# A change to a kernel

A Trainium2 kernel in Tile for eight cores. Each change is traced through the code before it is run; then its result is given, and at the end why.

## The inputs

From the reference program:

~~~python
kernel_name = 'mk_macaron_d2_jaxref_r8_792da3'
~~~

The reference program's inputs, by name, type and shape, before any split over the cores:

~~~text
L0_attn_x: bfloat16 [1, 2048, 128]
L0_attn_wq: bfloat16 [128, 128]
L0_attn_wk: bfloat16 [128, 128]
L0_attn_wv: bfloat16 [128, 128]
L0_attn_wo: bfloat16 [128, 128]
L0_attn_bo: bfloat16 [128]
L0_ffn_Wr: bfloat16 [8, 128]
L0_ffn_W1: bfloat16 [8, 128, 512]
L0_ffn_b1: bfloat16 [8, 512]
L0_ffn_Wo: bfloat16 [512, 128]
L0_ffn_bo: bfloat16 [128]
L0_ffn_gamma: bfloat16 [128]
L0_ffn_beta: bfloat16 [128]
L1_attn_W: bfloat16 [384, 128]
L1_attn_b: bfloat16 [384]
L1_ffn_W1: bfloat16 [512, 128]
L1_ffn_b1: bfloat16 [512]
L1_ffn_W2: bfloat16 [128, 512]
L1_ffn_b2: bfloat16 [128]
~~~

## The kernel

This version passes the check below.

~~~python
import concourse.bass as bass
import concourse.tile as tile
from concourse import mybir
from concourse.kernels.custom_comms.mesh import (
    tile_mesh_allgather_device,
    tile_mesh_alltoall_device,
)
F32 = mybir.dt.float32
F16 = mybir.dt.float16
BF16 = mybir.dt.bfloat16
AX = mybir.AxisListType.X
OP = mybir.AluOpType
ACT = mybir.ActivationFunctionType
GROUPS = [list(range(8))]
D = 128
SCALE = 8.0**-0.5
BIG = -1.0e30
def input_shard_spec():
    col8 = (None, ("core_a", "core_b", "hbm"))
    return {"L0_attn_wq": col8, "L0_attn_wk": col8, "L0_attn_wv": col8}
def kernel(tc: tile.TileContext, ins: dict, outs: list) -> None:
    nc = tc.nc
    out = outs[0]
    pid = nc.sync.partition_id()
    from contextlib import ExitStack
    es = ExitStack()
    with es:
        const = es.enter_context(tc.sbuf_pool(name="const", bufs=1))
        work = es.enter_context(tc.sbuf_pool(name="work", bufs=2))
        ppool = es.enter_context(tc.sbuf_pool(name="ppool", bufs=8))
        ps_s = es.enter_context(tc.psum_pool(name="ps_s", bufs=3))
        ps_t = es.enter_context(tc.psum_pool(name="ps_t", bufs=3))
        ps_c = es.enter_context(tc.psum_pool(name="ps_c", bufs=1))
        ps_m = es.enter_context(tc.psum_pool(name="ps_m", bufs=1))
        xb = const.tile([128, 2, D], BF16, name="xb")
        xsrc = ins["L0_attn_x"][0].rearrange("(k r p) d -> r p k d", k=2, r=8, p=128)
        nc.sync.dma_start(out=xb[:], in_=xsrc[bass.ds(pid, 1)].rearrange("o p k d -> p (o k) d"))
        w1 = const.tile([128, 8, 512], BF16, name="w1")
        w1src = ins["L0_ffn_W1"][:].rearrange("e h i -> h e i")
        for q in range(4):
            eng = nc.sync if q % 2 == 0 else nc.scalar
            eng.dma_start(out=w1[:, 2 * q : 2 * q + 2, :], in_=w1src[:, 2 * q : 2 * q + 2, :])
        wr = const.tile([8, D], BF16, name="wr")
        nc.scalar.dma_start(out=wr[:], in_=ins["L0_ffn_Wr"][:, :])
        b1e = const.tile([8, 512], BF16, name="b1e")
        nc.scalar.dma_start(out=b1e[:], in_=ins["L0_ffn_b1"][:, :])
        woe = const.tile([128, 4, D], BF16, name="woe")
        nc.sync.dma_start(out=woe[:], in_=ins["L0_ffn_Wo"][:].rearrange("(b f) d -> f b d", f=128))
        rows = const.tile([1, 4 * D + 512], BF16, name="rows")
        nc.scalar.dma_start(out=rows[:, 0:D], in_=ins["L0_ffn_bo"][:].unsqueeze(0))
        nc.scalar.dma_start(out=rows[:, D : 2 * D], in_=ins["L0_attn_bo"][:].unsqueeze(0))
        nc.scalar.dma_start(out=rows[:, 2 * D : 3 * D], in_=ins["L1_ffn_b2"][:].unsqueeze(0))
        nc.scalar.dma_start(out=rows[:, 3 * D : 3 * D + 512], in_=ins["L1_ffn_b1"][:].unsqueeze(0))
        gb = const.tile([1, 2 * D], BF16, name="gb")
        nc.sync.dma_start(out=gb[:, 0:D], in_=ins["L0_ffn_gamma"][:].unsqueeze(0))
        nc.sync.dma_start(out=gb[:, D : 2 * D], in_=ins["L0_ffn_beta"][:].unsqueeze(0))
        wqkv = const.tile([128, 3, 16], BF16, name="wqkv")
        nc.sync.dma_start(out=wqkv[:, 0, :], in_=ins["L0_attn_wq"][:, :])
        nc.sync.dma_start(out=wqkv[:, 1, :], in_=ins["L0_attn_wk"][:, :])
        nc.sync.dma_start(out=wqkv[:, 2, :], in_=ins["L0_attn_wv"][:, :])
        wo = const.tile([128, D], BF16, name="wo")
        nc.sync.dma_start(out=wo[:], in_=ins["L0_attn_wo"][:, :])
        w3 = const.tile([16, 3, D], BF16, name="w3")
        w3src = ins["L1_attn_W"][:].rearrange("(i r o) c -> r o i c", i=3, r=8, o=16)
        nc.sync.dma_start(out=w3[:], in_=w3src[bass.ds(pid, 1)].rearrange("u o i c -> (u o) i c"))
        b3 = const.tile([16, 3], BF16, name="b3")
        b3src = ins["L1_attn_b"][:].rearrange("(i r o) -> r o i", i=3, r=8, o=16)
        nc.sync.dma_start(
            out=b3[:], in_=b3src[bass.ds(pid, 1)].rearrange("u o i -> (u o) i"),
            allow_slow_non_contiguous=True,
        )
        f1 = const.tile([128, 4, D], BF16, name="f1")
        nc.scalar.dma_start(out=f1[:], in_=ins["L1_ffn_W1"][:].rearrange("(b f) c -> f b c", f=128))
        f2 = const.tile([128, 512], BF16, name="f2")
        nc.scalar.dma_start(out=f2[:], in_=ins["L1_ffn_W2"][:, :])
        idb = const.tile([128, 128], BF16, name="idb")
        nc.gpsimd.memset(idb[:], 0.0)
        nc.gpsimd.affine_select(
            out=idb[:], in_=idb[:], compare_op=OP.not_equal, fill=1.0, base=0,
            pattern=[[-1, 128]], channel_multiplier=1,
        )
        id16 = const.tile([128, 128], F16, name="id16")
        nc.gpsimd.tensor_copy(out=id16[:], in_=idb[:])
        mask_ts = const.tile([128, 128], BF16, name="mask_ts")
        nc.gpsimd.memset(mask_ts[:], 0.0)
        nc.gpsimd.affine_select(
            out=mask_ts[:], in_=mask_ts[:], compare_op=OP.is_ge, fill=BIG, base=0,
            pattern=[[-1, 128]], channel_multiplier=1,
        )
        mask_st = const.tile([128, 128], BF16, name="mask_st")
        nc.gpsimd.memset(mask_st[:], 0.0)
        nc.gpsimd.affine_select(
            out=mask_st[:], in_=mask_st[:], compare_op=OP.is_ge, fill=BIG, base=0,
            pattern=[[1, 128]], channel_multiplier=-1,
        )
        ones = const.tile([128, 512], BF16, name="ones")
        nc.vector.memset(ones[:], 1.0)
        onesf = const.tile([128, 128], F32, name="onesf")
        nc.vector.memset(onesf[:], 1.0)
        floor8 = const.tile([128, 8], F32, name="floor8")
        nc.vector.memset(floor8[:], -3.0e38)
        mhalf = const.tile([128, 2], F32, name="mhalf")
        nc.vector.memset(mhalf[:], -0.5)
        x = const.tile([128, 2, D], F32, name="x")
        nc.vector.tensor_copy(out=x[:], in_=xb[:])
        def psum_m(name):
            return ps_m.tile([128, 512], F32, name=name, tag="m")
        def rstd_of(mv, n, eps):
            ve = work.tile([128, n], F32, name="ve", tag=f"ve{n}")
            nc.gpsimd.tensor_scalar(
                out=ve[:], in0=mv[:, :, 1], scalar1=eps, scalar2=None, op0=OP.add
            )
            rs = work.tile([128, n], F32, name="rs", tag=f"rs{n}")
            nc.gpsimd.tensor_tensor(out=rs[:], in0=ve[:], in1=mhalf[:, 0:n], op=OP.pow)
            return rs
        def stats(srcs, eps):
            n = len(srcs)
            st = work.tile([128, n, 6], F32, name="st", tag=f"st{n}")
            mv = work.tile([128, n, 2], F32, name="mv", tag=f"mv{n}")
            for i, s in enumerate(srcs):
                nc.vector.bn_stats(out=st[:, i, :], in_=s)
                nc.vector.bn_aggr(out=mv[:, i, :], in_=st[:, i, :])
            return mv, rstd_of(mv, n, eps)
        def layernorm16(ks):
            mv, rs = stats([x[:, k, :] for k in ks], 1e-5)
            xn = work.tile([128, len(ks), D], F16, name="xn", tag=f"xn{len(ks)}")
            for i, k in enumerate(ks):
                nc.vector.tensor_scalar(
                    out=xn[:, i, :], in0=x[:, k, :], scalar1=mv[:, i, 0:1],
                    scalar2=rs[:, i : i + 1], op0=OP.subtract, op1=OP.mult,
                )
            return xn
        def transpose16(xn, n):
            pt = ps_m.tile([128, n, 128], F16, name="pt", tag="m")
            for i in range(n):
                nc.tensor.transpose(pt[:, i, :], xn[:, i, :], id16[:])
            xt = work.tile([128, n, 128], F16, name="xt", tag=f"xt{n}")
            nc.vector.tensor_copy(out=xt[:], in_=pt[:])
            return xt
        pg = psum_m("pg")
        nc.tensor.matmul(pg[:, 0 : 2 * D], lhsT=ones[0:1, 0:128], rhs=gb[:], start=True, stop=True)
        gbB = const.tile([128, 2, D], F32, name="gbB")
        nc.vector.tensor_scalar(
            out=gbB[:], in0=pg[:, 0 : 2 * D].rearrange("p (a d) -> p a d", a=2),
            scalar1=0.5, scalar2=None, op0=OP.mult,
        )
        pw = ps_m.tile([128, 8], BF16, name="pw", tag="m")
        nc.tensor.transpose(pw[:], wr[:], idb[0:8, 0:8])
        wrT = const.tile([128, 8], BF16, name="wrT")
        nc.vector.tensor_copy(out=wrT[:], in_=pw[:])
        def moe(ks):
            n = len(ks)
            xn = layernorm16(ks)
            xt = transpose16(xn, n)
            pl = ps_m.tile([128, n, 8], F32, name="pl", tag="m")
            for i in range(n):
                nc.tensor.matmul(pl[:, i, :], lhsT=xt[:, i, :], rhs=wrT[:], start=True, stop=True)
            mask = work.tile([128, n, 8], F16, name="mask", tag=f"mask{n}")
            for i in range(n):
                pm = work.tile([128, 9], F32, name="pm")
                nc.gpsimd.memset(pm[:, 0:1], -3.0e38)
                nc.vector.tensor_tensor_scan(
                    out=pm[:, 1:9], data0=pl[:, i, :], data1=floor8[:], initial=-3.0e38,
                    op0=OP.max, op1=OP.max,
                )
                ge = work.tile([128, 9], F32, name="ge")
                nc.vector.tensor_scalar(
                    out=ge[:], in0=pm[:], scalar1=pm[:, 8:9], scalar2=None, op0=OP.is_ge
                )
                nc.vector.tensor_tensor(
                    out=mask[:, i, :], in0=ge[:, 1:9], in1=ge[:, 0:8], op=OP.subtract
                )
            pmt = ps_m.tile([8, n, 128], F16, name="pmt", tag="m")
            for i in range(n):
                nc.tensor.transpose(pmt[:, i, :], mask[:, i, :], id16[:])
            mT = work.tile([8, n, 128], F16, name="mT", tag=f"mT{n}")
            nc.scalar.copy(out=mT[:], in_=pmt[:])
            xm = work.tile([128, 8, n, 128], F16, name="xm", tag=f"xm{n}")
            for i in range(n):
                dg = work.tile([128, 8, 128], F16, name="dg")
                for e in range(8):
                    eng = nc.vector if e % 2 == 0 else nc.gpsimd
                    eng.tensor_scalar(
                        out=dg[:, e, :], in0=id16[:], scalar1=mask[:, i, e : e + 1],
                        scalar2=1.0, op0=OP.mult, op1=OP.mult,
                    )
                for half in range(2):
                    px = ps_t.tile([128, 512], F32, name="px", tag="t")
                    nc.tensor.matmul(
                        px[:], lhsT=xn[:, i, :],
                        rhs=dg[:, 4 * half : 4 * half + 4, :], start=True, stop=True,
                    )
                    dst = xm[:, 4 * half : 4 * half + 4, i, :]
                    src = px[:].rearrange("p (e t) -> p e t", e=4)
                    if half == 0:
                        nc.vector.tensor_copy(out=dst, in_=src)
                    else:
                        nc.scalar.copy(out=dst, in_=src)
            g = work.tile([128, 4, n, 128], F16, name="g", tag=f"g{n}")
            for f in range(0, 4):
                ph = ps_s.tile([128, n, 128], F32, name="ph", tag="s")
                for e in range(8):
                    nc.tensor.matmul(
                        ph[:], lhsT=w1[:, e, 128 * f : 128 * f + 128], rhs=xm[:, e, :, :],
                        start=e == 0, stop=False,
                    )
                nc.tensor.matmul(
                    ph[:], lhsT=b1e[:, 128 * f : 128 * f + 128], rhs=mT[:], start=False, stop=True
                )
                nc.scalar.activation(out=g[:, f, :, :], in_=ph[:], func=ACT.Gelu)
            py = ps_m.tile([128, n, D], F32, name="py", tag="m")
            for i in range(n):
                for f in range(4):
                    nc.tensor.matmul(
                        py[:, i, :], lhsT=g[:, f, i, :], rhs=woe[:, f, :], start=f == 0, stop=False
                    )
                nc.tensor.matmul(
                    py[:, i, :], lhsT=ones[0:1, 0:128], rhs=rows[:, 0:D], start=False, stop=False
                )
                nc.tensor.matmul(py[:, i, :], lhsT=xt[:, i, :], rhs=id16[:], start=False, stop=True)
            mv, rs = stats([py[:, i, :] for i in range(n)], 1e-12)
            for i, k in enumerate(ks):
                xbeta = work.tile([128, D], F32, name="xbeta")
                nc.gpsimd.tensor_tensor(out=xbeta[:], in0=x[:, k, :], in1=gbB[:, 1, :], op=OP.add)
                yg = work.tile([128, D], F32, name="yg")
                nc.vector.scalar_tensor_tensor(
                    out=yg[:], in0=py[:, i, :], scalar=mv[:, i, 0:1], in1=gbB[:, 0, :],
                    op0=OP.subtract, op1=OP.mult,
                )
                nc.vector.scalar_tensor_tensor(
                    out=x[:, k, :], in0=yg[:], scalar=rs[:, i : i + 1], in1=xbeta[:],
                    op0=OP.mult, op1=OP.add,
                )
        w1q = const.tile([128, 512], F16, name="w1q")
        w2q = const.tile([128, 4, D], F16, name="w2q")
        def quantize(src_flat, dst, name):
            s = work.tile([128, 1], F32, name="qs")
            nc.vector.tensor_reduce(out=s[:], in_=src_flat, axis=AX, op=OP.add, apply_absolute_value=True)
            pq = psum_m("pq")
            nc.tensor.matmul(pq[:, 0:1], lhsT=onesf[:], rhs=s[:], start=True, stop=True)
            thr = work.tile([128, 2], F32, name="thr")
            nc.vector.tensor_scalar(
                out=thr[:, 0:1], in0=pq[:, 0:1], scalar1=0.5 / 65536, scalar2=0.5e-5, op0=OP.mult, op1=OP.add
            )
            nc.vector.tensor_scalar(
                out=thr[:, 1:2], in0=thr[:, 0:1], scalar1=-1.0, scalar2=None, op0=OP.mult
            )
            lo = work.tile([128, 512], F16, name="qlo")
            nc.vector.tensor_scalar(out=lo[:], in0=src_flat, scalar1=thr[:, 1:2], scalar2=None, op0=OP.is_lt)
            qt = work.tile([128, 512], F16, name="qt")
            nc.vector.scalar_tensor_tensor(
                out=qt[:], in0=src_flat, scalar=thr[:, 0:1], in1=lo[:], op0=OP.is_gt, op1=OP.subtract
            )
            pt = ps_m.tile([128, 4, 128], F16, name="pqt", tag="m")
            for b in range(4):
                nc.tensor.transpose(pt[:, b, :], qt[:, 128 * b : 128 * b + 128], id16[:])
            nc.vector.tensor_copy(out=dst, in_=pt[:])
        def ffn(ks):
            n = len(ks)
            xn = layernorm16(ks)
            xt = transpose16(xn, n)
            h = work.tile([128, 4, n, 128], F16, name="h", tag=f"h{n}")
            for i in range(n):
                ph = ps_m.tile([128, 4, 128], F32, name="pf", tag="m")
                for f in range(4):
                    nc.tensor.matmul(
                        ph[:, f, :], lhsT=w1q[:, 128 * f : 128 * f + 128], rhs=xt[:, i, :], start=True, stop=False
                    )
                    nc.tensor.matmul(
                        ph[:, f, :], lhsT=rows[:, 3 * D + 128 * f : 3 * D + 128 * f + 128],
                        rhs=ones[0:1, 0:128], start=False, stop=True,
                    )
                nc.scalar.activation(out=h[:, :, i, :], in_=ph[:], func=ACT.Relu)
                po = ps_m.tile([128, D], F32, name="po", tag="m")
                for f in range(4):
                    nc.tensor.matmul(po[:], lhsT=h[:, f, i, :], rhs=w2q[:, f, :], start=f == 0, stop=False)
                nc.tensor.matmul(
                    po[:], lhsT=ones[0:1, 0:128], rhs=rows[:, 2 * D : 3 * D], start=False, stop=True
                )
                k = ks[i]
                nc.vector.scalar_tensor_tensor(
                    out=x[:, k, :], in0=po[:], scalar=0.5, in1=x[:, k, :], op0=OP.mult, op1=OP.add
                )
        class Attn:
            pass
        def make_attn(idx):
            a = Attn()
            a.idx = idx
            a.wq = const.tile([128, 128], BF16, name=f"wq{idx}")
            a.wk = const.tile([128, 128], BF16, name=f"wk{idx}")
            a.wv = const.tile([128, 16], BF16, name=f"wv{idx}")
            a.kb = const.tile([128, 1], F32, name=f"kb{idx}")
            a.qb = const.tile([128, 1], F32, name=f"qb{idx}")
            nc.gpsimd.memset(a.wq[:], 0.0)
            nc.gpsimd.memset(a.wk[:], 0.0)
            a.mneg = [const.tile([128, 128], F16, name=f"mneg{idx}_{j}") for j in range(16)]
            for j in range(16):
                nc.gpsimd.memset(a.mneg[j][:], 0.0)
            nc.gpsimd.memset(a.kb[:], 1.0)
            nc.gpsimd.affine_select(
                out=a.kb[:], in_=a.kb[:], compare_op=OP.is_equal, fill=0.0, base=-72,
                pattern=[[0, 1]], channel_multiplier=1,
            )
            t2 = const.tile([128, 1], F32, name=f"kbt{idx}")
            nc.gpsimd.memset(t2[:], 1.0)
            nc.gpsimd.affine_select(
                out=t2[:], in_=t2[:], compare_op=OP.is_equal, fill=0.0, base=-104,
                pattern=[[0, 1]], channel_multiplier=1,
            )
            nc.gpsimd.tensor_tensor(out=a.kb[:], in0=a.kb[:], in1=t2[:], op=OP.add)
            if idx == 0:
                nc.gpsimd.tensor_copy(
                    out=wview(a.wq), in_=wqkv[:, 0, :].rearrange("p (h d) -> p h d", h=2).unsqueeze(1).broadcast_to([128, 2, 2, 8])
                )
                nc.gpsimd.tensor_copy(
                    out=wview(a.wk), in_=wqkv[:, 1, :].rearrange("p (h d) -> p h d", h=2).unsqueeze(1).broadcast_to([128, 2, 2, 8])
                )
                nc.gpsimd.tensor_copy(out=a.wv[:], in_=wqkv[:, 2, :])
                a.bvB = None
            else:
                p3 = ps_m.tile([128, 3, 16], BF16, name="p3", tag="m")
                for i in range(3):
                    nc.tensor.transpose(p3[:, i, :], w3[:, i, :], idb[0:16, 0:16])
                for i, w in ((0, a.wq), (1, a.wk)):
                    nc.vector.tensor_copy(
                        out=wview(w), in_=p3[:, i, :].rearrange("p (h d) -> p h d", h=2).unsqueeze(1).broadcast_to([128, 2, 2, 8])
                    )
                nc.vector.tensor_copy(out=a.wv[:], in_=p3[:, 2, :])
                sel = const.tile([16, 128], BF16, name="sel")
                nc.gpsimd.memset(sel[:], 0.0)
                nc.gpsimd.tensor_copy(
                    out=wview(sel),
                    in_=idb[0:16, 0:16].rearrange("p (h d) -> p h d", h=2).unsqueeze(1).broadcast_to([16, 2, 2, 8]),
                )
                pb = psum_m("pb")
                nc.tensor.matmul(pb[:, 0:2], lhsT=sel[:], rhs=b3[:, 0:2], start=True, stop=True)
                nc.vector.tensor_copy(out=a.qb[:], in_=pb[:, 0:1])
                nc.vector.scalar_tensor_tensor(
                    out=a.kb[:], in0=pb[:, 1:2], scalar=SCALE, in1=a.kb[:], op0=OP.mult, op1=OP.add
                )
                dv = const.tile([16, 16], F32, name="dv")
                nc.vector.tensor_scalar(
                    out=dv[:], in0=idb[0:16, 0:16], scalar1=b3[:, 2:3], scalar2=None, op0=OP.mult
                )
                pv = psum_m("pvb")
                nc.tensor.matmul(pv[:, 0:16], lhsT=onesf[0:16, :], rhs=dv[:], start=True, stop=True)
                a.bvB = const.tile([128, 16], F32, name="bvB")
                nc.vector.tensor_copy(out=a.bvB[:], in_=pv[:, 0:16])
            a.k = [const.tile([128, 512], F16, name=f"k{idx}_{t}") for t in range(4)]
            a.qs = [const.tile([64, 512], F16, name=f"qs{idx}_{t}") for t in range(4)]
            a.qt = [const.tile([128, 512], F16, name=f"qt{idx}_{t}") for t in range(4)]
            a.v = [const.tile([128, 4, 2, 9], F16, name=f"v{idx}_{t}") for t in range(4)]
            for t in range(4):
                nc.gpsimd.memset(a.v[t][:], 1.0)
            a.xall = [const.tile([128, 8, 128], F16, name=f"xall{idx}_{k}") for k in range(2)]
            a.send = [const.tile([128, 8, 16], F16, name=f"send{idx}_{k}") for k in range(2)]
            a.recv = [const.tile([128, 8, 16], F16, name=f"recv{idx}_{k}") for k in range(2)]
            return a
        def wview(w):
            return w[:].rearrange("p (c h z) -> p c h z", c=2, h=2)[:, :, :, 0:8]
        def gather(a, k):
            xn = layernorm16([k])
            xt = transpose16(xn, 1)
            tile_mesh_allgather_device(
                tc, a.xall[k][:], xt[:, 0, :], "R p f -> S p R f", replica_groups=GROUPS
            )
        def project(a, T):
            xa = a.xall[T // 2][:, 4 * (T % 2) : 4 * (T % 2) + 4, :]
            pk = ps_m.tile([128, 512], F32, name="pk", tag="m")
            nc.tensor.matmul(pk[:], lhsT=a.wk[:], rhs=xa, start=True, stop=True)
            nc.scalar.activation(
                out=a.k[T][:], in_=pk[:], func=ACT.Identity, scale=SCALE, bias=a.kb[:, 0:1]
            )
            pq = ps_m.tile([128, 512], F32, name="pqq", tag="m")
            nc.tensor.matmul(pq[:], lhsT=a.wq[:], rhs=xa, start=True, stop=True)
            if a.bvB is None:
                nc.scalar.copy(out=a.qs[T][:], in_=pq[0:64, :])
            else:
                nc.scalar.activation(
                    out=a.qs[T][:], in_=pq[0:64, :], func=ACT.Identity, bias=a.qb[0:64, 0:1]
                )
            pv = ps_m.tile([128, 4, 2, 8], F32, name="pvv", tag="m")
            for b in range(4):
                nc.tensor.matmul(
                    pv[:, b, :, :], lhsT=xa[:, b, :], rhs=a.wv[:], start=True, stop=True
                )
            if a.bvB is None:
                nc.vector.tensor_copy(out=a.v[T][:, :, :, 0:8], in_=pv[:])
            else:
                nc.vector.tensor_tensor(
                    out=a.v[T][:, :, :, 0:8], in0=pv[:],
                    in1=a.bvB[:].rearrange("p (h d) -> p h d", h=2).unsqueeze(1).broadcast_to([128, 4, 2, 8]),
                    op=OP.add,
                )
        def maxes(a, T):
            for i in range(4):
                j = 4 * T + i
                nch = T + 1
                part = work.tile([128, 2, 4], F32, name="part")
                mdst = a.mneg[j][:].rearrange("p (g z) -> p g z", g=4)[:, 2:4, 8]
                for c in range(nch):
                    w = 512 if c < T else 128 * (i + 1)
                    for h in range(2):
                        p = ps_s.tile([128, 512], F32, name="psS", tag="s")
                        diag = c == T
                        nc.tensor.matmul(
                            p[:, 0:w], lhsT=a.qs[T][32 * h : 32 * h + 32, 128 * i : 128 * i + 128],
                            rhs=a.k[c][32 * h : 32 * h + 32, 0:w], start=True, stop=True,
                        )
                        if diag:
                            nc.tensor.matmul(
                                p[:, 128 * i : 128 * i + 128], lhsT=idb[:], rhs=mask_ts[:],
                                start=False, stop=True, skip_group_check=True,
                            )
                        if nch == 1:
                            nc.vector.tensor_reduce(
                                out=mdst[:, h : h + 1], in_=p[:, 0:w], axis=AX, op=OP.max, negate=True
                            )
                        else:
                            nc.vector.tensor_reduce(
                                out=part[:, h, c : c + 1], in_=p[:, 0:w], axis=AX, op=OP.max
                            )
                if nch > 1:
                    nc.vector.tensor_reduce(
                        out=mdst, in_=part[:, :, 0:nch], axis=AX, op=OP.max, negate=True
                    )
            xa = a.xall[T // 2][:, 4 * (T % 2) : 4 * (T % 2) + 4, :]
            pq = ps_m.tile([128, 512], F32, name="pq2", tag="m")
            nc.tensor.matmul(pq[:], lhsT=a.wq[:], rhs=xa, start=True, stop=True)
            for i in range(4):
                nc.tensor.matmul(
                    pq[:, 128 * i : 128 * i + 128], lhsT=a.mneg[4 * T + i][:], rhs=id16[:],
                    start=False, stop=True, skip_group_check=True,
                )
            if a.bvB is None:
                nc.scalar.copy(out=a.qt[T][64:128, :], in_=pq[64:128, :])
            else:
                nc.scalar.activation(
                    out=a.qt[T][64:128, :], in_=pq[64:128, :], func=ACT.Identity, bias=a.qb[64:128, 0:1]
                )
        zero16 = const.tile([128, 128], F16, name="zero16")
        nc.vector.memset(zero16[:], 0.0)
        def exps(a, T):
            ctx = ps_c.tile([128, 4, 2, 9], F32, name="ctx", tag="c")
            nc.tensor.matmul(
                ctx[:].rearrange("p a b c -> p (a b c)"), lhsT=zero16[:], rhs=ones[:, 0:72],
                start=True, stop=True, skip_group_check=True,
            )
            for b in range(4 * T + 4):
                i0 = max(0, b - 4 * T)
                off = 128 * i0
                for h in range(2):
                    lo = 64 + 32 * h
                    p = ps_t.tile([128, 512], F32, name="psT", tag="t")
                    diag = b >= 4 * T
                    nc.tensor.matmul(
                        p[:, off:512],
                        lhsT=a.k[b // 4][lo : lo + 32, 128 * (b % 4) : 128 * (b % 4) + 128],
                        rhs=a.qt[T][lo : lo + 32, off:512], start=True, stop=True,
                    )
                    if diag:
                        nc.tensor.matmul(
                            p[:, off : off + 128], lhsT=idb[:], rhs=mask_st[:],
                            start=False, stop=True, skip_group_check=True,
                        )
                    pt = ppool.tile([128, 512], F16, name="pexp", tag="pexp")
                    nc.scalar.activation(out=pt[:, off:512], in_=p[:, off:512], func=ACT.Exp)
                    for i in range(i0, 4):
                        nc.tensor.matmul(
                            ctx[:, i, h, :], lhsT=pt[:, 128 * i : 128 * i + 128],
                            rhs=a.v[b // 4][:, b % 4, h, :], start=False, stop=True,
                            skip_group_check=True,
                        )
            rc = work.tile([128, 4, 2], F32, name="rc")
            nc.vector.reciprocal(out=rc[:], in_=ctx[:, :, :, 8])
            dst = a.send[T // 2][:, 4 * (T % 2) : 4 * (T % 2) + 4, :].rearrange("p r (h d) -> p r h d", h=2)
            nc.vector.tensor_tensor(
                out=dst, in0=ctx[:, :, :, 0:8], in1=rc[:].unsqueeze(3).broadcast_to([128, 4, 2, 8]), op=OP.mult
            )
        def back(a, k):
            tile_mesh_alltoall_device(tc, a.recv[k][:], a.send[k][:], replica_groups=GROUPS)
            if a.idx == 0:
                ct = transpose16(a.recv[k][:].rearrange("p r c -> p (r c)").unsqueeze(1), 1)
                po = psum_m("pao")
                nc.tensor.matmul(po[:, 0:D], lhsT=ct[:, 0, :], rhs=wo[:], start=True, stop=False)
                nc.tensor.matmul(
                    po[:, 0:D], lhsT=ones[0:1, 0:128], rhs=rows[:, D : 2 * D], start=False, stop=True
                )
                nc.vector.tensor_tensor(out=x[:, k, :], in0=x[:, k, :], in1=po[:, 0:D], op=OP.add)
            else:
                nc.vector.tensor_tensor(
                    out=x[:, k, :], in0=x[:, k, :],
                    in1=a.recv[k][:].rearrange("p r c -> p (r c)"), op=OP.add,
                )
        a0 = make_attn(0)
        moe([0, 1])
        gather(a0, 0)
        gather(a0, 1)
        a1 = make_attn(1)
        quantize(f1[:].rearrange("p b c -> p (b c)"), w1q[:].rearrange("p (b f) -> p b f", b=4), "f1")
        quantize(f2[:], w2q[:], "f2")
        def mid(k):
            back(a0, k)
            moe([k])
            ffn([k])
            gather(a1, k)
        project(a0, 0)
        project(a0, 1)
        maxes(a0, 0)
        maxes(a0, 1)
        exps(a0, 0)
        project(a0, 2)
        project(a0, 3)
        maxes(a0, 2)
        exps(a0, 1)
        mid(0)
        maxes(a0, 3)
        exps(a0, 2)
        exps(a0, 3)
        project(a1, 0)
        project(a1, 1)
        mid(1)
        maxes(a1, 0)
        maxes(a1, 1)
        exps(a1, 0)
        exps(a1, 1)
        back(a1, 0)
        ffn([0])
        project(a1, 2)
        project(a1, 3)
        maxes(a1, 2)
        exps(a1, 2)
        maxes(a1, 3)
        exps(a1, 3)
        back(a1, 1)
        ffn([1])
        xo = const.tile([128, 2, D], BF16, name="xo")
        nc.vector.tensor_copy(out=xo[:], in_=x[:])
        xg = const.tile([128, 8, 2 * D], BF16, name="xg")
        tile_mesh_allgather_device(
            tc, xg[:], xo[:].rearrange("p k d -> p (k d)"), "R p f -> S p R f", replica_groups=GROUPS
        )
        osrc = out[0].rearrange("(k r p) d -> p r k d", k=2, r=8, p=128)
        xgv = xg[:].rearrange("p r (k d) -> p r k d", k=2)
        for k in range(2):
            eng = nc.sync if k == 0 else nc.scalar
            eng.dma_start(out=osrc[:, :, k, :], in_=xgv[:, :, k, :])
~~~

## The check

Each version is built for the chip and then run in the instruction-level simulator with its race detector on. The run must end, and the outputs must be finite and agree with the reference within bounds. A version can fail by a data race, a semaphore race, a deadlock, NaN or inf, wrong values, a read of memory that it has not written, or a refusal by the build. The simulator fills memory that was never written with NaN and refuses most reads of bytes that still belong to an earlier tile. Tile gives a tile its slot at its first write; tiles of one tag take their slots in the order in which the code first writes them, while other ready work may be reordered; a deadlock over slots is found when the kernel is built.

## Change 1, to the kernel above

~~~diff
--- before.py
+++ after.py
@@ -31,7 +31,7 @@
         ps_s = es.enter_context(tc.psum_pool(name="ps_s", bufs=3))
         ps_t = es.enter_context(tc.psum_pool(name="ps_t", bufs=3))
         ps_c = es.enter_context(tc.psum_pool(name="ps_c", bufs=1))
-        ps_m = es.enter_context(tc.psum_pool(name="ps_m", bufs=1))
+        ps_m = ps_s
         xb = const.tile([128, 2, D], BF16, name="xb")
         xsrc = ins["L0_attn_x"][0].rearrange("(k r p) d -> r p k d", k=2, r=8, p=128)
         nc.sync.dma_start(out=xb[:], in_=xsrc[bass.ds(pid, 1)].rearrange("o p k d -> p (o k) d"))
@@ -81,18 +81,21 @@
         )
         id16 = const.tile([128, 128], F16, name="id16")
         nc.gpsimd.tensor_copy(out=id16[:], in_=idb[:])
-        mask_ts = const.tile([128, 128], BF16, name="mask_ts")
+        mask_ts = const.tile([128, 512], BF16, name="mask_ts")
         nc.gpsimd.memset(mask_ts[:], 0.0)
         nc.gpsimd.affine_select(
-            out=mask_ts[:], in_=mask_ts[:], compare_op=OP.is_ge, fill=BIG, base=0,
+            out=mask_ts[:, 384:512], in_=mask_ts[:, 384:512], compare_op=OP.is_ge, fill=BIG, base=0,
             pattern=[[-1, 128]], channel_multiplier=1,
         )
-        mask_st = const.tile([128, 128], BF16, name="mask_st")
-        nc.gpsimd.memset(mask_st[:], 0.0)
-        nc.gpsimd.affine_select(
-            out=mask_st[:], in_=mask_st[:], compare_op=OP.is_ge, fill=BIG, base=0,
-            pattern=[[1, 128]], channel_multiplier=-1,
-        )
+        i64 = const.tile([128, 64], BF16, name="i64")
+        nc.gpsimd.tensor_tensor(out=i64[:], in0=idb[:, 0:64], in1=idb[:, 64:128], op=OP.add)
+        maskh = const.tile([128, 2, 128], BF16, name="maskh")
+        nc.gpsimd.memset(maskh[:], 0.0)
+        for h in range(2):
+            nc.gpsimd.affine_select(
+                out=maskh[64 * h : 64 * h + 64], in_=maskh[64 * h : 64 * h + 64], compare_op=OP.is_ge, fill=BIG,
+                base=0, pattern=[[64, 2], [-1, 128]], channel_multiplier=1,
+            )
         ones = const.tile([128, 512], BF16, name="ones")
         nc.vector.memset(ones[:], 1.0)
         onesf = const.tile([128, 128], F32, name="onesf")
@@ -104,7 +107,7 @@
         x = const.tile([128, 2, D], F32, name="x")
         nc.vector.tensor_copy(out=x[:], in_=xb[:])
         def psum_m(name):
-            return ps_m.tile([128, 512], F32, name=name, tag="m")
+            return ps_m.tile([128, 512], F32, name=name, tag="s")
         def rstd_of(mv, n, eps):
             ve = work.tile([128, n], F32, name="ve", tag=f"ve{n}")
             nc.gpsimd.tensor_scalar(
@@ -131,7 +134,7 @@
                 )
             return xn
         def transpose16(xn, n):
-            pt = ps_m.tile([128, n, 128], F16, name="pt", tag="m")
+            pt = ps_m.tile([128, n, 128], F16, name="pt", tag="s")
             for i in range(n):
                 nc.tensor.transpose(pt[:, i, :], xn[:, i, :], id16[:])
             xt = work.tile([128, n, 128], F16, name="xt", tag=f"xt{n}")
@@ -144,7 +147,7 @@
             out=gbB[:], in0=pg[:, 0 : 2 * D].rearrange("p (a d) -> p a d", a=2),
             scalar1=0.5, scalar2=None, op0=OP.mult,
         )
-        pw = ps_m.tile([128, 8], BF16, name="pw", tag="m")
+        pw = ps_m.tile([128, 8], BF16, name="pw", tag="s")
         nc.tensor.transpose(pw[:], wr[:], idb[0:8, 0:8])
         wrT = const.tile([128, 8], BF16, name="wrT")
         nc.vector.tensor_copy(out=wrT[:], in_=pw[:])
@@ -152,7 +155,7 @@
             n = len(ks)
             xn = layernorm16(ks)
             xt = transpose16(xn, n)
-            pl = ps_m.tile([128, n, 8], F32, name="pl", tag="m")
+            pl = ps_m.tile([128, n, 8], F32, name="pl", tag="s")
             for i in range(n):
                 nc.tensor.matmul(pl[:, i, :], lhsT=xt[:, i, :], rhs=wrT[:], start=True, stop=True)
             mask = work.tile([128, n, 8], F16, name="mask", tag=f"mask{n}")
@@ -170,7 +173,7 @@
                 nc.vector.tensor_tensor(
                     out=mask[:, i, :], in0=ge[:, 1:9], in1=ge[:, 0:8], op=OP.subtract
                 )
-            pmt = ps_m.tile([8, n, 128], F16, name="pmt", tag="m")
+            pmt = ps_m.tile([8, n, 128], F16, name="pmt", tag="s")
             for i in range(n):
                 nc.tensor.transpose(pmt[:, i, :], mask[:, i, :], id16[:])
             mT = work.tile([8, n, 128], F16, name="mT", tag=f"mT{n}")
@@ -208,7 +211,7 @@
                     ph[:], lhsT=b1e[:, 128 * f : 128 * f + 128], rhs=mT[:], start=False, stop=True
                 )
                 nc.scalar.activation(out=g[:, f, :, :], in_=ph[:], func=ACT.Gelu)
-            py = ps_m.tile([128, n, D], F32, name="py", tag="m")
+            py = ps_m.tile([128, n, D], F32, name="py", tag="s")
             for i in range(n):
                 for f in range(4):
                     nc.tensor.matmul(
@@ -251,7 +254,7 @@
             nc.vector.scalar_tensor_tensor(
                 out=qt[:], in0=src_flat, scalar=thr[:, 0:1], in1=lo[:], op0=OP.is_gt, op1=OP.subtract
             )
-            pt = ps_m.tile([128, 4, 128], F16, name="pqt", tag="m")
+            pt = ps_m.tile([128, 4, 128], F16, name="pqt", tag="s")
             for b in range(4):
                 nc.tensor.transpose(pt[:, b, :], qt[:, 128 * b : 128 * b + 128], id16[:])
             nc.vector.tensor_copy(out=dst, in_=pt[:])
@@ -261,7 +264,7 @@
             xt = transpose16(xn, n)
             h = work.tile([128, 4, n, 128], F16, name="h", tag=f"h{n}")
             for i in range(n):
-                ph = ps_m.tile([128, 4, 128], F32, name="pf", tag="m")
+                ph = ps_m.tile([128, 4, 128], F32, name="pf", tag="s")
                 for f in range(4):
                     nc.tensor.matmul(
                         ph[:, f, :], lhsT=w1q[:, 128 * f : 128 * f + 128], rhs=xt[:, i, :], start=True, stop=False
@@ -271,7 +274,7 @@
                         rhs=ones[0:1, 0:128], start=False, stop=True,
                     )
                 nc.scalar.activation(out=h[:, :, i, :], in_=ph[:], func=ACT.Relu)
-                po = ps_m.tile([128, D], F32, name="po", tag="m")
+                po = ps_m.tile([128, D], F32, name="po", tag="s")
                 for f in range(4):
                     nc.tensor.matmul(po[:], lhsT=h[:, f, i, :], rhs=w2q[:, f, :], start=f == 0, stop=False)
                 nc.tensor.matmul(
@@ -283,6 +286,8 @@
                 )
         class Attn:
             pass
+        mneg = const.tile([128, 8, 128], F16, name="mneg")
+        nc.vector.memset(mneg[:], 0.0)
         def make_attn(idx):
             a = Attn()
             a.idx = idx
@@ -293,44 +298,41 @@
             a.qb = const.tile([128, 1], F32, name=f"qb{idx}")
             nc.gpsimd.memset(a.wq[:], 0.0)
             nc.gpsimd.memset(a.wk[:], 0.0)
-            a.mneg = [const.tile([128, 128], F16, name=f"mneg{idx}_{j}") for j in range(16)]
-            for j in range(16):
-                nc.gpsimd.memset(a.mneg[j][:], 0.0)
             nc.gpsimd.memset(a.kb[:], 1.0)
             nc.gpsimd.affine_select(
-                out=a.kb[:], in_=a.kb[:], compare_op=OP.is_equal, fill=0.0, base=-72,
+                out=a.kb[:], in_=a.kb[:], compare_op=OP.is_equal, fill=0.0, base=-8,
                 pattern=[[0, 1]], channel_multiplier=1,
             )
             t2 = const.tile([128, 1], F32, name=f"kbt{idx}")
             nc.gpsimd.memset(t2[:], 1.0)
             nc.gpsimd.affine_select(
-                out=t2[:], in_=t2[:], compare_op=OP.is_equal, fill=0.0, base=-104,
+                out=t2[:], in_=t2[:], compare_op=OP.is_equal, fill=0.0, base=-72,
                 pattern=[[0, 1]], channel_multiplier=1,
             )
             nc.gpsimd.tensor_tensor(out=a.kb[:], in0=a.kb[:], in1=t2[:], op=OP.add)
             if idx == 0:
                 nc.gpsimd.tensor_copy(
-                    out=wview(a.wq), in_=wqkv[:, 0, :].rearrange("p (h d) -> p h d", h=2).unsqueeze(1).broadcast_to([128, 2, 2, 8])
+                    out=wview(a.wq), in_=wqkv[:, 0, :].rearrange("p (h d) -> p h d", h=2)
                 )
                 nc.gpsimd.tensor_copy(
-                    out=wview(a.wk), in_=wqkv[:, 1, :].rearrange("p (h d) -> p h d", h=2).unsqueeze(1).broadcast_to([128, 2, 2, 8])
+                    out=wview(a.wk), in_=wqkv[:, 1, :].rearrange("p (h d) -> p h d", h=2)
                 )
                 nc.gpsimd.tensor_copy(out=a.wv[:], in_=wqkv[:, 2, :])
                 a.bvB = None
             else:
-                p3 = ps_m.tile([128, 3, 16], BF16, name="p3", tag="m")
+                p3 = ps_m.tile([128, 3, 16], BF16, name="p3", tag="s")
                 for i in range(3):
                     nc.tensor.transpose(p3[:, i, :], w3[:, i, :], idb[0:16, 0:16])
                 for i, w in ((0, a.wq), (1, a.wk)):
                     nc.vector.tensor_copy(
-                        out=wview(w), in_=p3[:, i, :].rearrange("p (h d) -> p h d", h=2).unsqueeze(1).broadcast_to([128, 2, 2, 8])
+                        out=wview(w), in_=p3[:, i, :].rearrange("p (h d) -> p h d", h=2)
                     )
                 nc.vector.tensor_copy(out=a.wv[:], in_=p3[:, 2, :])
                 sel = const.tile([16, 128], BF16, name="sel")
                 nc.gpsimd.memset(sel[:], 0.0)
                 nc.gpsimd.tensor_copy(
                     out=wview(sel),
-                    in_=idb[0:16, 0:16].rearrange("p (h d) -> p h d", h=2).unsqueeze(1).broadcast_to([16, 2, 2, 8]),
+                    in_=idb[0:16, 0:16].rearrange("p (h d) -> p h d", h=2),
                 )
                 pb = psum_m("pb")
                 nc.tensor.matmul(pb[:, 0:2], lhsT=sel[:], rhs=b3[:, 0:2], start=True, stop=True)
@@ -347,7 +349,7 @@
                 a.bvB = const.tile([128, 16], F32, name="bvB")
                 nc.vector.tensor_copy(out=a.bvB[:], in_=pv[:, 0:16])
             a.k = [const.tile([128, 512], F16, name=f"k{idx}_{t}") for t in range(4)]
-            a.qs = [const.tile([64, 512], F16, name=f"qs{idx}_{t}") for t in range(4)]
+            a.qs = [const.tile([128, 512], F16, name=f"qs{idx}_{t}") for t in range(4)]
             a.qt = [const.tile([128, 512], F16, name=f"qt{idx}_{t}") for t in range(4)]
             a.v = [const.tile([128, 4, 2, 9], F16, name=f"v{idx}_{t}") for t in range(4)]
             for t in range(4):
@@ -357,7 +359,7 @@
             a.recv = [const.tile([128, 8, 16], F16, name=f"recv{idx}_{k}") for k in range(2)]
             return a
         def wview(w):
-            return w[:].rearrange("p (c h z) -> p c h z", c=2, h=2)[:, :, :, 0:8]
+            return w[:].rearrange("p (h z) -> p h z", h=2)[:, :, 0:8]
         def gather(a, k):
             xn = layernorm16([k])
             xt = transpose16(xn, 1)
@@ -366,20 +368,20 @@
             )
         def project(a, T):
             xa = a.xall[T // 2][:, 4 * (T % 2) : 4 * (T % 2) + 4, :]
-            pk = ps_m.tile([128, 512], F32, name="pk", tag="m")
+            pk = ps_m.tile([128, 512], F32, name="pk", tag="s")
             nc.tensor.matmul(pk[:], lhsT=a.wk[:], rhs=xa, start=True, stop=True)
             nc.scalar.activation(
                 out=a.k[T][:], in_=pk[:], func=ACT.Identity, scale=SCALE, bias=a.kb[:, 0:1]
             )
-            pq = ps_m.tile([128, 512], F32, name="pqq", tag="m")
+            pq = ps_m.tile([128, 512], F32, name="pqq", tag="s")
             nc.tensor.matmul(pq[:], lhsT=a.wq[:], rhs=xa, start=True, stop=True)
             if a.bvB is None:
-                nc.scalar.copy(out=a.qs[T][:], in_=pq[0:64, :])
+                nc.scalar.copy(out=a.qs[T][:], in_=pq[:])
             else:
                 nc.scalar.activation(
-                    out=a.qs[T][:], in_=pq[0:64, :], func=ACT.Identity, bias=a.qb[0:64, 0:1]
-                )
-            pv = ps_m.tile([128, 4, 2, 8], F32, name="pvv", tag="m")
+                    out=a.qs[T][:], in_=pq[:], func=ACT.Identity, bias=a.qb[:, 0:1]
+                )
+            pv = ps_m.tile([128, 4, 2, 8], F32, name="pvv", tag="s")
             for b in range(4):
                 nc.tensor.matmul(
                     pv[:, b, :, :], lhsT=xa[:, b, :], rhs=a.wv[:], start=True, stop=True
@@ -396,86 +398,90 @@
             for i in range(4):
                 j = 4 * T + i
                 nch = T + 1
-                part = work.tile([128, 2, 4], F32, name="part")
-                mdst = a.mneg[j][:].rearrange("p (g z) -> p g z", g=4)[:, 2:4, 8]
+                part = work.tile([128, 2, 4], F32, name="part", bufs=4)
+                mdst = mneg[:, j % 8, :].rearrange("p (g z) -> p g z", g=2)[:, :, 8]
                 for c in range(nch):
                     w = 512 if c < T else 128 * (i + 1)
                     for h in range(2):
                         p = ps_s.tile([128, 512], F32, name="psS", tag="s")
-                        diag = c == T
                         nc.tensor.matmul(
-                            p[:, 0:w], lhsT=a.qs[T][32 * h : 32 * h + 32, 128 * i : 128 * i + 128],
-                            rhs=a.k[c][32 * h : 32 * h + 32, 0:w], start=True, stop=True,
+                            p[:, 0:w], lhsT=a.qs[T][64 * h : 64 * h + 64, 128 * i : 128 * i + 128],
+                            rhs=a.k[c][64 * h : 64 * h + 64, 0:w], start=True, stop=True,
                         )
-                        if diag:
-                            nc.tensor.matmul(
-                                p[:, 128 * i : 128 * i + 128], lhsT=idb[:], rhs=mask_ts[:],
-                                start=False, stop=True, skip_group_check=True,
-                            )
-                        if nch == 1:
-                            nc.vector.tensor_reduce(
-                                out=mdst[:, h : h + 1], in_=p[:, 0:w], axis=AX, op=OP.max, negate=True
+                        if c == T:
+                            junk = work.tile([128, 512], BF16, name="junk")
+                            nc.vector.tensor_tensor_reduce(
+                                out=junk[:, 0:w], in0=p[:, 0:w], in1=mask_ts[:, 512 - w : 512], scale=1.0,
+                                scalar=-3.0e38, op0=OP.add, op1=OP.max, accum_out=part[:, h, c : c + 1],
                             )
                         else:
                             nc.vector.tensor_reduce(
                                 out=part[:, h, c : c + 1], in_=p[:, 0:w], axis=AX, op=OP.max
                             )
-                if nch > 1:
-                    nc.vector.tensor_reduce(
-                        out=mdst, in_=part[:, :, 0:nch], axis=AX, op=OP.max, negate=True
-                    )
+                nc.vector.tensor_reduce(
+                    out=mdst, in_=part[:, :, 0:nch], axis=AX, op=OP.max, negate=True
+                )
             xa = a.xall[T // 2][:, 4 * (T % 2) : 4 * (T % 2) + 4, :]
-            pq = ps_m.tile([128, 512], F32, name="pq2", tag="m")
+            pq = ps_m.tile([128, 512], F32, name="pq2", tag="s")
             nc.tensor.matmul(pq[:], lhsT=a.wq[:], rhs=xa, start=True, stop=True)
             for i in range(4):
                 nc.tensor.matmul(
-                    pq[:, 128 * i : 128 * i + 128], lhsT=a.mneg[4 * T + i][:], rhs=id16[:],
+                    pq[:, 128 * i : 128 * i + 128], lhsT=mneg[:, (4 * T + i) % 8, :], rhs=id16[:],
                     start=False, stop=True, skip_group_check=True,
                 )
             if a.bvB is None:
-                nc.scalar.copy(out=a.qt[T][64:128, :], in_=pq[64:128, :])
+                nc.scalar.copy(out=a.qt[T][:], in_=pq[:])
             else:
                 nc.scalar.activation(
-                    out=a.qt[T][64:128, :], in_=pq[64:128, :], func=ACT.Identity, bias=a.qb[64:128, 0:1]
+                    out=a.qt[T][:], in_=pq[:], func=ACT.Identity, bias=a.qb[:, 0:1]
                 )
         zero16 = const.tile([128, 128], F16, name="zero16")
         nc.vector.memset(zero16[:], 0.0)
         def exps(a, T):
-            ctx = ps_c.tile([128, 4, 2, 9], F32, name="ctx", tag="c")
-            nc.tensor.matmul(
-                ctx[:].rearrange("p a b c -> p (a b c)"), lhsT=zero16[:], rhs=ones[:, 0:72],
-                start=True, stop=True, skip_group_check=True,
-            )
+            ctx = ps_c.tile([128, 2, 512], F32, name="ctx", tag="c")
+            for u in range(2):
+                nc.tensor.matmul(
+                    ctx[:, u, 0:72], lhsT=zero16[64 * u : 64 * u + 64, :], rhs=ones[64 * u : 64 * u + 64, 0:72],
+                    start=True, stop=True, skip_group_check=True,
+                )
+            cv = ctx[:, :, 0:72].rearrange("p u (i h d) -> p u i h d", i=4, h=2)
             for b in range(4 * T + 4):
                 i0 = max(0, b - 4 * T)
                 off = 128 * i0
+                pts = []
                 for h in range(2):
-                    lo = 64 + 32 * h
+                    lo = 64 * h
                     p = ps_t.tile([128, 512], F32, name="psT", tag="t")
-                    diag = b >= 4 * T
                     nc.tensor.matmul(
                         p[:, off:512],
-                        lhsT=a.k[b // 4][lo : lo + 32, 128 * (b % 4) : 128 * (b % 4) + 128],
-                        rhs=a.qt[T][lo : lo + 32, off:512], start=True, stop=True,
-                    )
-                    if diag:
-                        nc.tensor.matmul(
-                            p[:, off : off + 128], lhsT=idb[:], rhs=mask_st[:],
-                            start=False, stop=True, skip_group_check=True,
-                        )
+                        lhsT=a.k[b // 4][lo : lo + 64, 128 * (b % 4) : 128 * (b % 4) + 128],
+                        rhs=a.qt[T][lo : lo + 64, off:512], start=True, stop=True,
+                    )
+                    if b >= 4 * T:
+                        for u in range(2):
+                            nc.tensor.matmul(
+                                p[:, off + 64 * u : off + 64 * u + 64], lhsT=maskh[lo : lo + 64, u, :],
+                                rhs=i64[lo : lo + 64, :], start=False, stop=True, skip_group_check=True,
+                            )
                     pt = ppool.tile([128, 512], F16, name="pexp", tag="pexp")
                     nc.scalar.activation(out=pt[:, off:512], in_=p[:, off:512], func=ACT.Exp)
-                    for i in range(i0, 4):
-                        nc.tensor.matmul(
-                            ctx[:, i, h, :], lhsT=pt[:, 128 * i : 128 * i + 128],
-                            rhs=a.v[b // 4][:, b % 4, h, :], start=False, stop=True,
-                            skip_group_check=True,
-                        )
+                    pts.append(pt)
+                for i in range(i0, 4):
+                    for h in range(2):
+                        for u in range(2):
+                            nc.tensor.matmul(
+                                cv[:, u, i, h, :], lhsT=pts[h][64 * u : 64 * u + 64, 128 * i : 128 * i + 128],
+                                rhs=a.v[b // 4][64 * u : 64 * u + 64, b % 4, h, :], start=False, stop=True,
+                                skip_group_check=True,
+                            )
+            c0 = work.tile([128, 4, 2, 9], F32, name="c0")
+            nc.vector.tensor_copy(out=c0[:], in_=cv[:, 0])
+            nc.vector.tensor_tensor(out=c0[:], in0=c0[:], in1=cv[:, 1], op=OP.add)
             rc = work.tile([128, 4, 2], F32, name="rc")
-            nc.vector.reciprocal(out=rc[:], in_=ctx[:, :, :, 8])
+            nc.vector.reciprocal(out=rc[:], in_=c0[:, :, :, 8])
             dst = a.send[T // 2][:, 4 * (T % 2) : 4 * (T % 2) + 4, :].rearrange("p r (h d) -> p r h d", h=2)
             nc.vector.tensor_tensor(
-                out=dst, in0=ctx[:, :, :, 0:8], in1=rc[:].unsqueeze(3).broadcast_to([128, 4, 2, 8]), op=OP.mult
+                out=dst, in0=c0[:, :, :, 0:8], in1=rc[:].unsqueeze(3).broadcast_to([128, 4, 2, 8]), op=OP.mult
             )
         def back(a, k):
             tile_mesh_alltoall_device(tc, a.recv[k][:], a.send[k][:], replica_groups=GROUPS)
@@ -496,39 +502,39 @@
         moe([0, 1])
         gather(a0, 0)
         gather(a0, 1)
-        a1 = make_attn(1)
-        quantize(f1[:].rearrange("p b c -> p (b c)"), w1q[:].rearrange("p (b f) -> p b f", b=4), "f1")
-        quantize(f2[:], w2q[:], "f2")
         def mid(k):
             back(a0, k)
             moe([k])
             ffn([k])
             gather(a1, k)
         project(a0, 0)
+        maxes(a0, 0)
         project(a0, 1)
-        maxes(a0, 0)
+        exps(a0, 0)
         maxes(a0, 1)
-        exps(a0, 0)
         project(a0, 2)
         project(a0, 3)
+        exps(a0, 1)
+        quantize(f1[:].rearrange("p b c -> p (b c)"), w1q[:].rearrange("p (b f) -> p b f", b=4), "f1")
+        quantize(f2[:], w2q[:], "f2")
+        a1 = make_attn(1)
         maxes(a0, 2)
-        exps(a0, 1)
+        exps(a0, 2)
         mid(0)
         maxes(a0, 3)
-        exps(a0, 2)
+        project(a1, 0)
         exps(a0, 3)
-        project(a1, 0)
+        maxes(a1, 0)
         project(a1, 1)
         mid(1)
-        maxes(a1, 0)
+        exps(a1, 0)
         maxes(a1, 1)
-        exps(a1, 0)
+        project(a1, 2)
+        project(a1, 3)
         exps(a1, 1)
+        maxes(a1, 2)
         back(a1, 0)
         ffn([0])
-        project(a1, 2)
-        project(a1, 3)
-        maxes(a1, 2)
         exps(a1, 2)
         maxes(a1, 3)
         exps(a1, 3)
~~~

### Trace

1. Hunks in order.
- `ps_m = ps_s`: the one-bank pool goes; every tag "m" tile becomes tag "s", 3 slots.
- `mask_ts` grows to [128, 512]; `mask_st` is replaced by `i64` [128, 64] and `maskh` [128, 2, 128].
- `mneg`: 32 private tiles become one [128, 8, 128] tile indexed `j % 8`.
- `kb` ones move from rows 72/104 to 8/72; `wview` uses two groups of 64; `qs` has 128 rows.
- `maxes`: K=64 slices, the mask goes in through `tensor_tensor_reduce`, and `part` has `bufs=4`.
- `exps`: `ctx` is [128, 2, 512]; the work is split over row halves u; `c0` sums them.
- The call order at the end changes.

2. PSUM space. `ps_s` takes 3 banks and `ps_t` 3. `ctx` is 2·512·4 = 4096 bytes, so 2 banks. The sum is 8 of 8, and `ctx[:, u, :]` is exactly one 2 KiB bank.

3. Can tag "s" deadlock with 3 slots? In `project`, `pk`, `pq`, `pv` each end at one copy that needs no later "s" tile. In `moe`, `pt` ends at the copy to `xt`, `pl` at the scans, `pmt` at `mT`, each `ph` at Gelu, `py` at the first `scalar_tensor_tensor` of each `i`; no "s" tile is first written between `py` and those reads. In `make_attn(1)`, `p3` ends at the `a.wv` copy and `pb` at the `kb` update. In `maxes` each `psS` ends at its own reduce. Every release depends only on earlier tiles, so order of first write cannot lock.

4. Layout of rows. `wview(w)` fills columns 64h..64h+7. `kb` is 1 at rows 8 and 72. `mdst` takes column 8 of each group of 64, that is 8 and 72. The matmul with `lhsT=mneg[...]`, `rhs=id16` puts -max of query t in rows 8 and 72 of `pq`. Rows 64h+8 of `k` are 1, so scores get -max once. Does `qs` already carry something at row 8? In `project` the `wq` column 8 is zero, and `qb` comes from `sel`, whose column 8 is zero; so row 8 of `qs` is 0 and the max is of raw scores. All 128 rows of `qs`, `qt`, `k` are written by full-height copies. For idx 0 `qb` is never written, but the `bvB is None` arm does not read it.

5. `maxes` by hand. T=0, i=0: w=128, c=0=T, `mask_ts[:, 384:512]` is the triangle (t - s >= 0 kept). i=3: w=512, columns 0..383 zero, the last 128 triangular over block 3. T=3, i=1: c=0..2 use w=512 and plain max; c=3 uses w=256 with `mask_ts[:, 256:512]`, triangle on columns 128..255. Correct. The op has one PSUM input (`p`) and one SBUF input, within the one-PSUM-input limit. `accum_out` is F32; `junk` is BF16, never read, and -1e30 fits it. Every `part` element in `0:nch` is written before the final reduce: nch=1 reads `[:, :, 0:1]`, written by h=0 and h=1.

6. Sharing `mneg`. T and T+2 share slots, and so do a0 and a1. `maxes(a0, 2)` rewrites slots 0..3 after `maxes(a0, 0)` read them in its `pq2` matmuls; both are accesses of one tile that Tile orders. Columns other than 8 and 72 stay zero from the one memset. Each call reads the slots that it just wrote: T=3 gives j=12..15, slots 4..7.

7. Row tiles in one bank. The Trainium skill's PSUM page says that different row tiles may not write one bank at once. In `exps`, do halves of the contraction meet? `cv[:, u, ...]` with rows 64u..64u+63 goes to bank u only, and the zeroing matmul for u uses the same rows and the same bank. In a score tile `p`, the score uses rows lo..lo+63 and the two mask matmuls use `maskh[lo : lo + 64, ...]` and `i64[lo : lo + 64, :]`: same row tile. Heads have separate `p` tiles. `maxes` likewise, with its PE mask removed. A reused slot has a ScalarE or VectorE reader between, which Tile orders.

8. Accumulation bits. Zeroing with `start=True` sets bits on columns 0..71 of bank u; later `start=False` matmuls add. In `p`, mask columns off..off+127 lie inside the score's columns off..511, so they add too. `pq2` is written whole before the `mneg` adds.

9. Mask values. The mask output at key s, query 64u+t' gains `maskh[lo + t', u, s]`, since `i64[p, t']` is 1 where p mod 64 = t'. The select keeps 0 where t' + 64u - s >= 0, as causality asks, if the channel index counts from the slice's first partition. If for h=1 it counted absolute partitions, the condition would be 64 too loose and head 1 would be wrong. No line here settles that: every other `affine_select` starts at partition 0, and the Trainium skill does not say. The per-h loop with identical `base=0` fits only the relative reading, which also matches an instruction that carries a start address and a channel count. This remains a residual risk.

10. `exps` tail. `c0` copies `cv[:, 0]` ([128, 4, 2, 9]), then adds `cv[:, 1]`: one PSUM input each. Column 8 is the sum of exponentials, since `v[..., 8]` is 1. Two `pexp` tiles are held per b out of 8; `psT` frees at its exp. For b=4T+3, off=384 and only i=3 reads columns 384..511, which were written.

11. Call order. `exps(a0, 0)` follows `maxes(a0, 0)` and needs only k[0]. `quantize` and `make_attn(1)` come before `mid(0)`, whose `ffn` and `gather(a1, 0)` use them; `mid` looks up `a1` when called. `project(a1, 0)` and `(a1, 1)` follow `mid(0)`; `(a1, 2)` and `(a1, 3)` follow `mid(1)`, which fills `xall[1]`. `exps(a0, 2)` and `(a0, 3)` precede `mid(1)`'s `back(a0, 1)`. `back(a1, 0)` follows `exps(a1, 0)` and `(a1, 1)`. All reads have earlier writers.

12. SBUF: 32 `mneg` tiles of 256 bytes give way to 2 KiB; `junk`, `mask_ts` and `c0` add about 3 to 4 KiB. Use shrinks.

13. Weighing. No fault is found in the printed lines. The riskiest new access is the pair of row halves accumulating context, closed by `cv[:, u, i, h, :]`, which gives each half its own bank. What remains open is the channel base of `affine_select` at partition 64 and the builder's acceptance of `tensor_tensor_reduce`. The forecast is a pass.

Verdict before the run: it passes the check (chance of passing: 79 in 100).

### Result

The version passed the check.

## Why change 1 passed

A near version produced NaN or inf:

~~~text
concourse.bass_interp.WorkerFailure: Worker process crashed during simulation: 3 (exit code 1)
Worker 3 raised bass_rust.NonfiniteError: pexp_497 has 1 nonfinite elements, 0.006103515625%
~~~

From that version to this one:

~~~diff
--- before.py
+++ after.py
@@ -88,4 +88,13 @@
             pattern=[[-1, 128]], channel_multiplier=1,
         )
+        i64 = const.tile([128, 64], BF16, name="i64")
+        nc.gpsimd.tensor_tensor(out=i64[:], in0=idb[:, 0:64], in1=idb[:, 64:128], op=OP.add)
+        maskh = const.tile([128, 2, 128], BF16, name="maskh")
+        nc.gpsimd.memset(maskh[:], 0.0)
+        for h in range(2):
+            nc.gpsimd.affine_select(
+                out=maskh[64 * h : 64 * h + 64], in_=maskh[64 * h : 64 * h + 64], compare_op=OP.is_ge, fill=BIG,
+                base=0, pattern=[[64, 2], [-1, 128]], channel_multiplier=1,
+            )
         ones = const.tile([128, 512], BF16, name="ones")
         nc.vector.memset(ones[:], 1.0)
@@ -449,11 +458,12 @@
                         rhs=a.qt[T][lo : lo + 64, off:512], start=True, stop=True,
                     )
+                    if b >= 4 * T:
+                        for u in range(2):
+                            nc.tensor.matmul(
+                                p[:, off + 64 * u : off + 64 * u + 64], lhsT=maskh[lo : lo + 64, u, :],
+                                rhs=i64[lo : lo + 64, :], start=False, stop=True, skip_group_check=True,
+                            )
                     pt = ppool.tile([128, 512], F16, name="pexp", tag="pexp")
                     nc.scalar.activation(out=pt[:, off:512], in_=p[:, off:512], func=ACT.Exp)
-                    if b >= 4 * T:
-                        nc.gpsimd.affine_select(
-                            out=pt[:, off : off + 128], in_=pt[:, off : off + 128], compare_op=OP.is_ge,
-                            fill=0.0, base=0, pattern=[[1, 128]], channel_multiplier=-1,
-                        )
                     pts.append(pt)
                 for i in range(i0, 4):
~~~

The easiest place to break is the order of causal mask and `Exp` in `exps`. The maximum that enters through `mneg` covers only permitted keys, because `maxes` adds `mask_ts` before reducing. A later key in a diagonal block can therefore score well above it, and its exponential goes into `pexp`, an F16 tile that holds nothing above 65504, so an excess of about 11.1 overflows.

This version adds the mask in PSUM first: `lhsT=maskh[lo : lo + 64, u, :]` with `rhs=i64[lo : lo + 64, :]` and `start=False` adds `BIG` to each forbidden score, and only then does `func=ACT.Exp` run, giving 0.

The near version ran `Exp` on unmasked scores, less that maximum, and wrote zeros afterwards with `affine_select`. Its message reports one nonfinite element of `pexp_497`, 0.006103515625%, which is 1 of 16384, or 128 by 128. That is the size of a diagonal block, also of the whole `pt[:, off:512]` at `off` = 384. The message does not name its position or instruction, but the two versions differ before `Exp` only in the forbidden scores, so the element is an overflowed forbidden score.

The rule comes from the code and the message: in this check, zeroing with `affine_select`, which reads the tile through `in_`, after an exponential that has overflowed is too late. The mask's own row tiles stay apart, since each score tile uses rows `lo` to `lo + 63` throughout.

The trace in hindsight. The forecast was right. Steps 8 and 9 decided it, showing that the mask matmuls add inside the score's columns and follow causality. No step asked why the mask must precede `Exp`; step 13 named the row halves of the context as the riskiest access, which is a different risk.

Step 11 is false in "needs only k[0]": `exps(a0, 0)` also reads `a.qt[0]` and `a.v[0]`, written earlier by `maxes(a0, 0)` and `project(a0, 0)`.

Step 9's reading of the channel base was a guess. The pass settles it for the simulator: channels count from the slice's first partition, as the second head needs. It also settles that the builder accepts `tensor_tensor_reduce` here. No run on a chip is shown.

To carry over. When a change moves a causal mask across an exponential, check that the subtracted maximum covers every score still unmasked there; if it covers only permitted keys, a forbidden score's exponential can overflow, above all with an F16 output, and adding the mask before the exponential prevents that.
